# Graph layer: averaged message, layer norm, two adjacency convolutions with SiLU

A Trainium2 kernel in raw Bass, and a series of changes to it. Each change is traced through the code, then its result is given.

Sweep one walks 64 row pairs `v` (four column quarters of sixteen pairs): SP loads `raw1` slots, the tensor engine accumulates the message in `m_ps`, and the vector engine adds degrees in `dg` and takes the layer-norm statistics of the updated `x`. Sweep two walks 64 pieces of four units: the vector engine turns adjacency blocks, ACT rounds those of split units into `at_hi`, GpSimd or the vector engine writes the remainder `at_lo` through `lo3`, and the tensor engine accumulates groups in `dg`. Each pair of groups is copied to `nT`, multiplied by `w` into `m_ps`, and finished by `add_bias`, `silu` and, from round 4, `residual`. Because `sweep1.close()` precedes the sweep-two allocations, both sweeps use the same SBUF bytes. Counted waits on named semaphores order the engines, the DMAs and that reuse.

## The inputs

The reference program's inputs, by name, type and shape:

~~~text
x: float32 [4096, 128]
adj: float32 [4096, 4096]
L1_gnn_W: float32 [128, 128]
L1_gnn_b: float32 [128]
~~~

## The kernel

This version passes the check below.

~~~python
import concourse.bass as bass
from concourse import mybir
from contextlib import ExitStack
P = 128
N = 4096
NT = N // P
EPS = 1e-5
FLT_MAX = 3.4028234663852886e38
QUARTERS = 4
QC = N // QUARTERS
PAIRS = NT // 2
RAW1 = 5
RISE = 14
RING1 = 5
HEAD = ((0, 4), (4, 16), (16, 32))
WHOLE1 = (0, 1, 4, 7, 10, 13, 15)
WHOLE1_LAST = (0, 1, 4, 7, 10, 12, 13, 14, 15)
WHOLE1_FIRST = (0, 1, 2, 3, 4, 5, 7, 10, 13, 15)
LATE_ROWS = (2, 3, 5)
SPLIT_ROWS = (6, 8, 9, 11, 12, 14) + LATE_ROWS
NODES_AT = (3, 6, 9, 12)
SB = 32
BC = QC // (P // SB)
GROUP = 512
GB = GROUP // SB
GROUPS = N // GROUP
UC = 2
QU = 4
QT = QU * UC
WHOLE3 = (0, 5, 10, 15)
DVE_EVEN, DVE_ODD = (3, 13), (3, 8, 13)
DVE_LAG = 3
SPLIT3 = tuple(j for j in range(QUARTERS * QU) if j not in WHOLE3)
RAW3 = 4
TURN = 5
RING3 = 4
ORDER = (0, 1, 2, 3, 4, 5, 6, 7, 7, 6, 0, 1, 2, 3, 4, 5)
FIRST = ((0, 0), (0, 1), (0, 2), (1, 0), (1, 1), (1, 2), (0, 3), (1, 3))
PIECES = FIRST + tuple((n, q) for n in range(2, 2 * GROUPS) for q in range(QUARTERS))
SWEEP2 = GROUPS * QUARTERS
UNITS3 = QU * len(PIECES)
EARLY3 = (60, 61, 62, 63)
AHEAD3 = (1, 2)
PIECE0_SP, PIECE0_ACT = (53, 55), (53, 56)
KEPT = range(SWEEP2, SWEEP2 + RAW3)
STORE_AT = (47, 55, 63)
SP_BLOCKS, ACT_BLOCKS = (0, 1), (2, 3)
def build(nc, x_in, adj, w_in, b_in, out):
    f32, f32r = mybir.dt.float32, mybir.dt.float32r
    ALU, ACT = mybir.AluOpType, mybir.ActivationFunctionType
    x_tiles = x_in.rearrange("(t p) d -> p t d", p=P)
    adj_tiles = adj.rearrange("(t p) c -> p t c", p=P)
    adj_blocks = adj.rearrange("(t p) c -> p t c", p=SB)
    nodes = "(q b m c) d -> q b c m d"
    x_nodes = x_in.rearrange(nodes, q=QUARTERS, b=P // SB, m=QT, c=SB)
    out_nodes = out.rearrange(nodes, q=QUARTERS, b=P // SB, m=QT, c=SB)
    ctx = ExitStack()
    with ctx:
        def sb(name, shape, dt=f32, into=ctx):
            return into.enter_context(nc.sbuf_tensor(name, shape, dt))
        def ps(name, shape):
            return ctx.enter_context(nc.psum_tensor(name, shape, f32))
        def sem(name):
            return ctx.enter_context(nc.semaphore(name))
        x = sb("x", [P, NT, P])
        ident = sb("ident", [P, P])
        ones = sb("ones", [P, 2])
        consts = sb("consts", [P, 3])
        f2_hi = sb("f2_hi", [P, UC * len(SPLIT3), P], f32r)
        f2_lo = sb("f2_lo", [P, UC * len(SPLIT3), P], f32r)
        f2_w = sb("f2_w", [P, UC * len(WHOLE3), P])
        stats = sb("stats", [P, 16, 6])
        mv = sb("mv", [P, NT, 2])
        norm = sb("norm", [P, 4, NT])
        deg, inv_deg = sb("deg", [P, QT]), sb("inv_deg", [P, QT])
        sweep1, sweep2 = ExitStack(), ExitStack()
        a_hi = sb("a_hi", [P, RING1, QC], f32r, into=sweep1)
        a_lo = sb("a_lo", [P, RING1, QC], f32r, into=sweep1)
        h_hi = sb("h_hi", [P, 2 * len(SPLIT_ROWS), P], f32r, into=sweep1)
        h_lo = sb("h_lo", [P, 2 * len(SPLIT_ROWS), P], f32r, into=sweep1)
        raw1 = sb("raw1", [P, RAW1, 2, QC], into=sweep1)
        h = sb("h", [P, NT, P], into=sweep1)
        msgT = sb("msgT", [P, QC], into=sweep1)
        degs = sb("degs", [P, QC], into=sweep1)
        u = sb("u", [P, QT, P], into=sweep1)
        sweep1.close()
        raw3 = {n: sb(f"raw3_{n}", [P, GB, BC], into=sweep2) for n in (1, 2)}
        at_hi = sb("at_hi", [P, RING3, UC, GROUP], f32r, into=sweep2)
        at_lo = sb("at_lo", [P, RING3, UC, GROUP], f32r, into=sweep2)
        f3_hi = sb("f3_hi", [P, UC * len(SPLIT3), P], f32r, into=sweep2)
        f3_lo = sb("f3_lo", [P, UC * len(SPLIT3), P], f32r, into=sweep2)
        w = sb("w", [P, P], into=sweep2)
        bias = sb("bias", [P, P], into=sweep2)
        spare = sb("spare", [P, 256], into=sweep2)
        raw3[3] = sb("raw3_3", [P, GB, BC], into=sweep2)
        f3_w = sb("f3_w", [P, UC * len(WHOLE3), P], into=sweep2)
        nT = sb("nT", [P, 2, QC], into=sweep2)
        zs = sb("zs", [P, 2, QT, P], into=sweep2)
        raw3[0] = sb("raw3_0", [P, GB, BC], into=sweep2)
        turned = sb("turned", [P, TURN, UC, GROUP], into=sweep2)
        sweep2.close()
        m_ps = ps("m_ps", [P, QC])
        dg = ps("dg", [P, 2, QC])
        tp = ps("tp", [P, 2, 512])
        x_loaded = [sem(f"x_loaded{b}") for b in range(len(HEAD))]
        nodes_loaded = [sem(f"nodes_loaded{q}") for q in range(QUARTERS)]
        w_loaded, b_loaded = sem("w_loaded"), sem("b_loaded")
        consts_set, consts_ready = sem("consts_set"), sem("consts_ready")
        raw1_loaded = [sem(f"raw1_loaded{n}") for n in range(RAW1)]
        mv_ready = sem("mv_ready")
        norm_ready = sem("norm_ready")
        h_ready = sem("h_ready")
        h_lo_ready = sem("h_lo_ready")
        late_rounded = sem("late_rounded")
        hi1_done, lo1_done = sem("hi1_done"), sem("lo1_done")
        deg_added = sem("deg_added")
        degs_ready = sem("degs_ready")
        main1_done, rest1_done = sem("main1_done"), sem("rest1_done")
        half_done = sem("half_done")
        msgT_copied = sem("msgT_copied")
        msg_turned = sem("msg_turned")
        inv_ready = sem("inv_ready")
        u_ready = sem("u_ready")
        relu_done = sem("relu_done")
        h2_ready = sem("h2_ready")
        dve_step, act_step, pool_step = sem("dve_step"), sem("act_step"), sem("pool_step")
        raw3_loaded = [sem(f"raw3_loaded{n}") for n in range(RAW3)]
        t3_done = sem("t3_done")
        hi3_done = sem("hi3_done")
        lo3_pool, lo3_dve = sem("lo3_pool"), sem("lo3_dve")
        main3_done, rest3_done = sem("main3_done"), sem("rest3_done")
        n_copied = sem("n_copied")
        xw_done = sem("xw_done")
        z_ready = sem("z_ready")
        x1_split, x1_ready = sem("x1_split"), sem("x1_ready")
        silu_done = sem("silu_done")
        y_ready = sem("y_ready")
        y_out = [sem("y_out0"), sem("y_out1")]
        block = ctx.enter_context(nc.Block())
        def whole1(v):
            return v % PAIRS in {0: WHOLE1_FIRST, QUARTERS - 1: WHOLE1_LAST}.get(v // PAIRS, WHOLE1)
        splits1 = [v for v in range(QUARTERS * PAIRS) if not whole1(v)]
        def split1(v):
            return splits1.index(v)
        def split_before(v):
            return sum(s < v for s in splits1)
        def whole3(unit):
            return PIECES[unit // QU][1] * QU + unit % QU in WHOLE3
        splits3 = [unit for unit in range(UNITS3) if not whole3(unit)]
        def split3(unit):
            return splits3.index(unit)
        def by_dve(unit):
            n, q = PIECES[unit // QU]
            return q * QU + unit % QU in (DVE_ODD if n % 2 else DVE_EVEN)
        def wait_lo3(eng, unit):
            mine = [s for s in splits3 if by_dve(s) == by_dve(unit)]
            eng.wait_ge(lo3_dve if by_dve(unit) else lo3_pool, mine.index(unit) + 1)
        def lo3(eng, unit):
            s = split3(unit)
            eng.wait_ge(hi3_done, s + 1)
            if s == RING3 - 1:
                eng.wait_ge(main1_done, QUARTERS * PAIRS - 3)
                eng.wait_ge(deg_added, QUARTERS * PAIRS - 3)
            if s >= RING3:
                eng.wait_ge(rest3_done, s - RING3 + 1)
            return eng.tensor_tensor(at_lo[:, s % RING3], turned_tile(unit), at_hi[:, s % RING3].bitcast(f32),
                                     ALU.subtract)
        def turned_tile(unit):
            if by_dve(unit):
                return dg[:, 1, :].rearrange("p (m r) -> p m r", m=UC)
            return turned[:, unit % TURN]
        def last_unit(n):
            return max(QU * i + QU - 1 for i in range(len(PIECES)) if PIECES[i][0] == n)
        def first_unit(n):
            return min(QU * i for i in range(len(PIECES)) if PIECES[i][0] == n)
        def piece_loads(i):
            return i // RAW3 + (1 if i < SWEEP2 else 0)
        def pair_of(n):
            return n // 2
        def group_after(unit, later):
            ends = [n for n in range(2 * GROUPS) if last_unit(n) == unit - later]
            return ends[0] if ends else None
        def compact(tiles, kind):
            return UC * kind.index(tiles // UC) + tiles % UC
        def split_tiles(q):
            return sum(UC for j in SPLIT3 if j < q * QU)
        def turned_free(eng, unit):
            back = unit - TURN
            if by_dve(unit):
                earlier = [s for s in splits3 if by_dve(s) and s < unit]
                if earlier:
                    wait_lo3(eng, earlier[-1])
                else:
                    eng.wait_ge(degs_ready, QUARTERS)
            elif back >= 0:
                if whole3(back):
                    eng.wait_ge(main3_done, back + 1)
                else:
                    wait_lo3(eng, back)
        def raw3_free(eng, i):
            if i in (1, 2):
                eng.wait_ge(main1_done, splits1[-1] + 1)
                eng.wait_ge(lo1_done, 2 * len(splits1))
                eng.wait_ge(rest1_done, len(splits1))
            elif i == 3:
                eng.wait_ge(main1_done, QUARTERS * PAIRS - 4)
                eng.wait_ge(deg_added, QUARTERS * PAIRS - 4)
            elif i >= RAW3:
                eng.wait_ge(t3_done, QU * (i - RAW3 + 1))
        def load3(eng, i, blocks):
            n, q = PIECES[i]
            rows = slice(ORDER[n] * GB, (ORDER[n] + 1) * GB)
            raw3_free(eng, i)
            for b in blocks:
                eng.dma_start(raw3[i % RAW3][b * SB:(b + 1) * SB],
                              adj_blocks[:, rows, q * QC + b * BC:q * QC + (b + 1) * BC])\
                   .then_inc(raw3_loaded[i % RAW3], 16)
        def parts(r):
            return (0, 1) if r == GROUPS - 1 else (0,)
        def tiles(r, part):
            n = QT // len(parts(r))
            return slice(part * n, (part + 1) * n)
        def store(eng, r, part, blocks):
            q, m = ORDER[2 * r] // 2, tiles(r, part)
            eng.wait_ge(y_ready, r - QUARTERS + part + 1)
            for b in blocks:
                eng.dma_start(out_nodes[q, b][:, m], zs[b * SB:(b + 1) * SB, r % 2, m]).then_inc(y_out[r % 2], 16)
        def turned_nodes(dst, half=None):
            blocks = slice(0, P // SB) if half is None else slice(2 * half, 2 * half + 2)
            return dst.rearrange("p (m b c) -> p b m c", b=P // SB, c=SB)[:, blocks]
        def natural(src):
            return src.rearrange("p (b m c) -> p b m c", m=QT, c=SB)
        @block.sync
        def _(sp):
            def load1(v):
                q, k = v // PAIRS, v % PAIRS
                if v >= RAW1:
                    back = v - RAW1
                    sp.wait_ge(deg_added, back + 1)
                    if whole1(back):
                        sp.wait_ge(main1_done, back + 1)
                    else:
                        sp.wait_ge(lo1_done, 2 * split1(back) + 2)
                sp.dma_start(raw1[:, v % RAW1], adj_tiles[:, 2 * k:2 * k + 2, q * QC:(q + 1) * QC])\
                  .then_inc(raw1_loaded[v % RAW1], 16)
            for b, (lo, hi) in enumerate(HEAD):
                sp.dma_start(h[:, lo:hi], x_tiles[:, lo:hi]).then_inc(x_loaded[b], 16)
                load1(b)
            for v in range(len(HEAD), QUARTERS * PAIRS):
                load1(v)
                if v in PIECE0_SP:
                    load3(sp, 0, SP_BLOCKS[PIECE0_SP.index(v):][:1])
                if v % PAIRS in NODES_AT:
                    q, b = v // PAIRS, NODES_AT.index(v % PAIRS)
                    sp.dma_start(x[b * SB:(b + 1) * SB, q * QT:(q + 1) * QT], x_nodes[q, b])\
                      .then_inc(nodes_loaded[q], 16)
            for i in range(1, len(PIECES)):
                if i not in KEPT:
                    load3(sp, i, SP_BLOCKS)
                if i in STORE_AT:
                    store(sp, GROUPS // 2 + STORE_AT.index(i), 0, range(P // SB))
            for part in parts(GROUPS - 1):
                store(sp, GROUPS - 1, part, SP_BLOCKS)
            for r in (0, 1):
                sp.wait_ge(y_out[r], 16 * (P // SB) * sum(len(parts(n)) for n in range(QUARTERS + r, GROUPS, 2)))
        @block.tensor
        def _(pe):
            def main1(v, half):
                q, k = v // PAIRS, v % PAIRS
                cols = slice(half * 512, (half + 1) * 512)
                acc = m_ps[:, cols]
                if half == 0:
                    pe.wait_ge(raw1_loaded[v % RAW1], 16 * (v // RAW1 + 1))
                    if whole1(v):
                        pe.wait_ge(h_ready, 2 * k + 2)
                    else:
                        pe.wait_ge(h_lo_ready, SPLIT_ROWS.index(k) + 1)
                if k == 0 and q > 0:
                    pe.wait_ge(msgT_copied, 2 * (q - 1) + half + 1)
                for i in range(2):
                    first = k == 0 and i == 0
                    if whole1(v):
                        last = k == PAIRS - 1 and i == 1 and whole1(v - 1)
                        mm = pe.matmul(acc, h[:, 2 * k + i], raw1[:, v % RAW1, i, cols], start=first, stop=last)
                    else:
                        r, s = 2 * SPLIT_ROWS.index(k) + i, 2 * split1(v) + i
                        if half == 0:
                            pe.wait_ge(hi1_done, s + 1)
                        pe.matmul(acc, h_hi[:, r], a_hi[:, s % RING1, cols], start=first, stop=False)
                        mm = pe.matmul(acc, h_lo[:, r], a_hi[:, s % RING1, cols], start=False, stop=False)
                if half == 1:
                    mm.then_inc(main1_done, 1)
                elif k == PAIRS - 1 and whole1(v - 1):
                    mm.then_inc(half_done, 1)
            def rest1(v, half):
                k = v % PAIRS
                cols = slice(half * 512, (half + 1) * 512)
                for i in range(2):
                    r, s = 2 * SPLIT_ROWS.index(k) + i, 2 * split1(v) + i
                    if half == 0:
                        pe.wait_ge(lo1_done, s + 1)
                    mm = pe.matmul(m_ps[:, cols], h_hi[:, r], a_lo[:, s % RING1, cols], start=False,
                                   stop=k == PAIRS - 2 and i == 1)
                if half == 0 and k == PAIRS - 2:
                    mm.then_inc(half_done, 1)
                if half == 1:
                    mm.then_inc(rest1_done, 1)
            def pair1(v):
                before = v % PAIRS > 0 and not whole1(v - 1)
                if v % PAIRS == PAIRS - 1:
                    for half in range(2):
                        main1(v, half)
                        if before:
                            rest1(v - 1, half)
                else:
                    main1(v, 0)
                    main1(v, 1)
                    if before:
                        rest1(v - 1, 0)
                        rest1(v - 1, 1)
            def turn_message(q, part):
                if part == 0:
                    pe.wait_ge(degs_ready, q + 1)
                    pe.wait_ge(u_ready, 2 * q)
                    for m in range(QT):
                        mm = pe.matmul(tp[:, 1, m:m + 1], degs[:, m * P:(m + 1) * P],
                                       ones[:, 0:1], start=True, stop=True)
                    mm.then_inc(msg_turned, 1)
                    pe.wait_ge(msgT_copied, 2 * q + 2)
                else:
                    pe.wait_ge(inv_ready, q + 1)
                for m in range(QT // 2):
                    t = part * (QT // 2) + m
                    mm = pe.transpose(tp[:, part, m * P:(m + 1) * P], msgT[:, t * P:(t + 1) * P], ident[:, :])
                mm.then_inc(msg_turned, 1)
            def main3(unit):
                n, q = PIECES[unit // QU]
                j = q * QU + unit % QU
                f_hi, f_lo, f_w = (f2_hi, f2_lo, f2_w) if n < GROUPS else (f3_hi, f3_lo, f3_w)
                acc = dg[:, 0, (n % 2) * 512:(n % 2 + 1) * 512]
                first = unit == first_unit(n)
                if first and n < 2:
                    pe.wait_ge(degs_ready, QUARTERS)
                elif first:
                    pe.wait_ge(n_copied, n - 1)
                if n == 0 and unit % QU == 0:
                    pe.wait_ge(h2_ready, q + 1)
                if n == GROUPS and unit % QU == 0:
                    pe.wait_ge(x1_ready, q + 1)
                if whole3(unit):
                    pe.wait_ge(t3_done, unit + 1)
                    for c in range(UC):
                        mm = pe.matmul(acc, f_w[:, UC * WHOLE3.index(j) + c], turned[:, unit % TURN, c],
                                       start=first and c == 0, stop=False)
                else:
                    s, r = split3(unit) % RING3, UC * SPLIT3.index(j)
                    pe.wait_ge(hi3_done, split3(unit) + 1)
                    for c in range(UC):
                        pe.matmul(acc, f_hi[:, r + c], at_hi[:, s, c], start=first and c == 0, stop=False)
                        mm = pe.matmul(acc, f_lo[:, r + c], at_hi[:, s, c], start=False, stop=False)
                mm.then_inc(main3_done, 1)
            def rest3(unit):
                n, q = PIECES[unit // QU]
                s, r = split3(unit) % RING3, UC * SPLIT3.index(q * QU + unit % QU)
                f_hi = f2_hi if n < GROUPS else f3_hi
                wait_lo3(pe, unit)
                for c in range(UC):
                    mm = pe.matmul(dg[:, 0, (n % 2) * 512:(n % 2 + 1) * 512], f_hi[:, r + c], at_lo[:, s, c],
                                   start=False, stop=unit + 1 == last_unit(n) and c == UC - 1)
                mm.then_inc(rest3_done, 1)
            def xw(r):
                pe.wait_ge(n_copied, 2 * r + 2)
                pe.wait_ge(z_ready, r)
                if r == 0:
                    pe.wait_ge(w_loaded, 16)
                for part in parts(r):
                    for m in range(QT)[tiles(r, part)]:
                        mm = pe.matmul(m_ps[:, m * P:(m + 1) * P], nT[:, r % 2, m * P:(m + 1) * P], w[:, :],
                                       start=True, stop=True)
                    mm.then_inc(xw_done, 1)
            pe.wait_ge(consts_ready, 1)
            for _ in range(RISE):
                pe.matmul(tp[:, 0, 0:P], ident[:, :], ident[:, :], start=True, stop=True)
            for v in range(QUARTERS * PAIRS):
                pair1(v)
                if v >= PAIRS and v % PAIRS == 2:
                    turn_message(v // PAIRS - 1, 0)
                if v >= PAIRS and v % PAIRS == 9:
                    turn_message(v // PAIRS - 1, 1)
            for unit in range(UNITS3):
                main3(unit)
                if unit > 0 and not whole3(unit - 1):
                    rest3(unit - 1)
                if unit == 1:
                    turn_message(QUARTERS - 1, 0)
                if unit == 7:
                    turn_message(QUARTERS - 1, 1)
                ended = group_after(unit, 4)
                if ended is not None and ended % 2 == 1:
                    xw(pair_of(ended))
            xw(GROUPS - 1)
        @block.scalar
        def _(act):
            def relu(dst, src, t):
                return act.activation(dst, src, ACT.Relu, bias=norm[:, 3, t:t + 1], scale=norm[:, 2, t:t + 1])
            def norm_rows(k):
                for b in range(len(HEAD)):
                    if HEAD[b][0] == 2 * k:
                        act.wait_ge(norm_ready, b + 1)
                for t in (2 * k, 2 * k + 1):
                    if k in splits1:
                        relu(h_hi[:, 2 * SPLIT_ROWS.index(k) + t % 2], h[:, t], t)
                    relu(h[:, t], h[:, t], t).then_inc(h_ready, 1)
            def round_late(k):
                r = 2 * SPLIT_ROWS.index(k)
                act.wait_ge(h_ready, 2 * k + 2)
                act.activation(h_hi[:, r:r + 2], h[:, 2 * k:2 * k + 2], ACT.Copy).then_inc(late_rounded, 1)
            def hi1(v):
                act.wait_ge(raw1_loaded[v % RAW1], 16 * (v // RAW1 + 1))
                for i in range(2):
                    s = 2 * split1(v) + i
                    if s >= RING1:
                        act.wait_ge(main1_done, splits1[(s - RING1) // 2] + 1)
                        act.wait_ge(lo1_done, s - RING1 + 1)
                    act.activation(a_hi[:, s % RING1], raw1[:, v % RAW1, i], ACT.Copy).then_inc(hi1_done, 1)
            def copy_message(q):
                act.wait_ge(msg_turned, 3 * q)
                act.wait_ge(half_done, q + 1)
                act.activation(turned_nodes(msgT[:, :], 0), natural(m_ps[:, 0:512]), ACT.Copy).then_inc(msgT_copied, 1)
                act.wait_ge(main1_done, (q + 1) * PAIRS)
                act.wait_ge(rest1_done, split_before((q + 1) * PAIRS))
                act.activation(turned_nodes(msgT[:, :], 1), natural(m_ps[:, 512:1024]), ACT.Copy).then_inc(msgT_copied, 1)
            def relu2(q):
                act.wait_ge(norm_ready, len(HEAD) + q + 1)
                act.wait_ge(h2_ready, q)
                for m in range(QT):
                    t = q * QT + m
                    if t // UC in SPLIT3:
                        relu(f2_hi[:, compact(t, SPLIT3)], x[:, t], t)
                        ins = relu(u[:, compact(t, SPLIT3) - split_tiles(q)], x[:, t], t)
                    else:
                        ins = relu(f2_w[:, compact(t, WHOLE3)], x[:, t], t)
                ins.then_inc(relu_done, 1)
            def hi3(unit):
                s = split3(unit)
                act.wait_ge(t3_done, unit + 1)
                if s == 0:
                    act.wait_ge(main1_done, splits1[-1] + 1)
                    act.wait_ge(rest1_done, len(splits1))
                if s >= RING3:
                    act.wait_ge(main3_done, splits3[s - RING3] + 1)
                    wait_lo3(act, splits3[s - RING3])
                act.activation(at_hi[:, s % RING3], turned_tile(unit), ACT.Copy).then_inc(hi3_done, 1)
            def copy_n(n):
                r = pair_of(n)
                act.wait_ge(main3_done, last_unit(n) + 1)
                act.wait_ge(rest3_done, split3(last_unit(n) - 1) + 1)
                act.wait_ge(xw_done, r - 1) if r >= 2 else None
                half = ORDER[n] % 2
                act.activation(turned_nodes(nT[:, r % 2], half),
                               natural(dg[:, 0, (n % 2) * 512:(n % 2 + 1) * 512]), ACT.Copy).then_inc(n_copied, 1)
            def silu(r, part=0):
                z = zs[:, r % 2, tiles(r, part)]
                act.wait_ge(z_ready, r + part + 1)
                act.activation(z, z, ACT.Silu).then_inc(silu_done, 1)
            def x1_hi(r):
                act.wait_ge(silu_done, r + 1)
                for mm in range(QU):
                    j, tiles = r * QU + mm, slice(UC * mm, UC * mm + UC)
                    dst = f3_w if j in WHOLE3 else f3_hi
                    at = UC * (WHOLE3 if j in WHOLE3 else SPLIT3).index(j)
                    ins = act.activation(dst[:, at:at + UC], zs[:, r % 2, tiles], ACT.Copy)
                ins.then_inc(x1_split, 1)
            normed = 0
            for v in splits1:
                while normed < PAIRS and normed < v + 3:
                    norm_rows(normed)
                    normed += 1
                if v == splits1[split_before(PAIRS)]:
                    for late in LATE_ROWS:
                        round_late(late)
                if v >= PAIRS and v == splits1[split_before(v // PAIRS * PAIRS)]:
                    copy_message(v // PAIRS - 1)
                hi1(v)
                if v >= 2 * PAIRS and v == splits1[split_before(v // PAIRS * PAIRS)]:
                    relu2(v // PAIRS - 2)
                if v in PIECE0_ACT:
                    load3(act, 0, ACT_BLOCKS[PIECE0_ACT.index(v):][:1])
            load3(act, 1, ACT_BLOCKS)
            load3(act, 2, ACT_BLOCKS)
            for unit in AHEAD3:
                hi3(unit)
            relu2(QUARTERS - 2)
            copy_message(QUARTERS - 1)
            for unit in range(UNITS3):
                if not whole3(unit) and unit not in AHEAD3:
                    hi3(unit)
                i = unit // QU + RAW3 - 1
                if unit == 1:
                    load3(act, 3, ACT_BLOCKS)
                if unit % QU == 0 and RAW3 <= i < len(PIECES) and i not in KEPT:
                    load3(act, i, ACT_BLOCKS)
                if unit == 7:
                    act.dma_start(w[:, :], w_in).then_inc(w_loaded, 16)
                    act.dma_start(bias[:, :], b_in.rearrange("(a d) -> a d", a=1).to_broadcast([P, P]))\
                       .then_inc(b_loaded, 16)
                if unit == 17:
                    relu2(QUARTERS - 1)
                ended = group_after(unit, 4)
                if ended is not None:
                    copy_n(ended)
                ended = group_after(unit, 9)
                if ended is not None and ended % 2 == 1:
                    silu(pair_of(ended))
                    if ended < GROUPS:
                        x1_hi(pair_of(ended))
            copy_n(2 * GROUPS - 1)
            for part in parts(GROUPS - 1):
                silu(GROUPS - 1, part)
            for part in parts(GROUPS - 1):
                store(act, GROUPS - 1, part, ACT_BLOCKS)
        @block.vector
        def _(dve):
            count = [0]
            def step(ins):
                count[0] += 1
                ins.then_inc(dve_step, 1)
                dve.wait_ge(dve_step, count[0])
            def statistics(src, tiles, ready):
                dve.wait_ge(mv_ready, ready)
                for n, t in enumerate(tiles):
                    ins = dve.bn_stats(stats[:, n, :], src[:, t])
                step(ins)
                for n, t in enumerate(tiles):
                    ins = dve.bn_aggr(mv[:, t, :], stats[:, n, :])
                return ins
            def head(b):
                dve.wait_ge(x_loaded[b], 16)
                statistics(h, range(*HEAD[b]), b).then_inc(mv_ready, 1)
            def add_degrees(v):
                src = raw1[:, v % RAW1]
                dve.wait_ge(raw1_loaded[v % RAW1], 16 * (v // RAW1 + 1))
                if v % PAIRS == 0:
                    if v > 0:
                        dve.wait_ge(degs_ready, v // PAIRS)
                    dve.tensor_copy(dg[:, :, :], src).then_inc(deg_added, 1)
                else:
                    dve.wait_ge(deg_added, v)
                    dve.tensor_tensor(dg[:, :, :], src, dg[:, :, :], ALU.add).then_inc(deg_added, 1)
            def sum_degrees(q):
                dve.wait_ge(deg_added, (q + 1) * PAIRS)
                dve.wait_ge(msg_turned, 3 * q)
                total = turned_nodes(degs[:, :])
                step(dve.tensor_copy(total, natural(dg[:, 0, :])))
                dve.tensor_tensor(total, natural(dg[:, 1, :]), total, ALU.add).then_inc(degs_ready, 1)
            def invert(q):
                total, inv, finite = (tp[:, 1, n * QT:(n + 1) * QT] for n in range(3))
                clamped = deg[:, :]
                dve.wait_ge(msg_turned, 3 * q + 1)
                step(dve.reciprocal(inv, total))
                step(dve.tensor_scalar(clamped, inv, -FLT_MAX, FLT_MAX, ALU.max, ALU.min))
                step(dve.tensor_tensor(finite, inv, clamped, ALU.is_equal))
                dve.tensor_tensor(inv_deg[:, :], clamped, finite, ALU.mult).then_inc(inv_ready, 1)
            def add_message(q, part):
                dve.wait_ge(msg_turned, 3 * q + 2 + part)
                dve.wait_ge(inv_ready, q + 1)
                if part == 0:
                    dve.wait_ge(nodes_loaded[q], 16 * (P // SB))
                for m in range(QT // 2):
                    k = part * (QT // 2) + m
                    row = x[:, q * QT + k, :]
                    ins = dve.scalar_tensor_tensor(out=row, in0=tp[:, part, m * P:(m + 1) * P],
                                                   scalar=inv_deg[:, k:k + 1], in1=row, op0=ALU.mult, op1=ALU.add)
                ins.then_inc(u_ready, 1)
            def node_statistics(q, part):
                dve.wait_ge(u_ready, 2 * q + part + 1)
                k = q * QT + part * (QT // 2)
                ins = statistics(x, range(k, k + QT // 2), len(HEAD) + q)
                if part == 1:
                    ins.then_inc(mv_ready, 1)
            def turn3(unit):
                i, m = unit // QU, unit % QU * UC
                if unit % QU == 0:
                    dve.wait_ge(raw3_loaded[i % RAW3], 16 * (P // SB) * piece_loads(i))
                turned_free(dve, unit)
                src = raw3[i % RAW3][:, :, m * SB:(m + UC) * SB].rearrange("p t (m c) -> p m t c", c=SB)
                dst = turned_tile(unit).rearrange("p m (t r) -> p m t r", r=SB)
                dve.transpose(dst, src).then_inc(t3_done, 1)
            def add_bias(r, part=0):
                m = tiles(r, part)
                dve.wait_ge(xw_done, r + part + 1)
                if r == 0:
                    dve.wait_ge(b_loaded, 16)
                if 2 <= r < QUARTERS + 2:
                    dve.wait_ge(x1_ready, r - 1)
                elif r >= QUARTERS + 2:
                    dve.wait_ge(y_out[r % 2], 16 * (P // SB))
                dve.tensor_tensor(zs[:, r % 2, m], m_ps[:, :].rearrange("p (t d) -> p t d", d=P)[:, m],
                                  bias[:, :].rearrange("p (a d) -> p a d", a=1)
                                  .to_broadcast([P, QT // len(parts(r)), P]), ALU.add).then_inc(z_ready, 1)
            def residual(r, part=0):
                q, m = ORDER[2 * r] // 2, tiles(r, part)
                y = zs[:, r % 2, m]
                dve.wait_ge(silu_done, r + part + 1)
                dve.tensor_tensor(y, y, x[:, q * QT:(q + 1) * QT][:, m], ALU.add).then_inc(y_ready, 1)
            head(0)
            head(1)
            for v in range(QUARTERS * PAIRS):
                add_degrees(v)
                if v == 0:
                    head(2)
                q, k = v // PAIRS - 1, v % PAIRS
                if q >= 0:
                    if k == 7:
                        invert(q)
                    if k == 8:
                        add_message(q, 0)
                    if k == 9:
                        node_statistics(q, 0)
                    if k == 12:
                        add_message(q, 1)
                    if k == 13:
                        node_statistics(q, 1)
                if k == PAIRS - 1:
                    sum_degrees(q + 1)
                if v in EARLY3:
                    turn3(EARLY3.index(v))
            last = QUARTERS - 1
            for unit in range(len(EARLY3), UNITS3):
                turn3(unit)
                if unit == 7:
                    invert(last)
                if unit == 8:
                    add_message(last, 0)
                if unit == 9:
                    node_statistics(last, 0)
                if unit == 12:
                    add_message(last, 1)
                if unit == 13:
                    node_statistics(last, 1)
                if by_dve(unit - DVE_LAG):
                    lo3(dve, unit - DVE_LAG).then_inc(lo3_dve, 1)
                ended = group_after(unit, 9)
                if ended is not None and ended % 2 == 1:
                    add_bias(pair_of(ended))
                ended = group_after(unit, 14)
                if ended is not None and ended % 2 == 1 and ended >= GROUPS:
                    residual(pair_of(ended))
            for unit in range(UNITS3 - DVE_LAG, UNITS3):
                if by_dve(unit):
                    lo3(dve, unit).then_inc(lo3_dve, 1)
            for part in parts(GROUPS - 1):
                add_bias(GROUPS - 1, part)
            for part in parts(GROUPS - 1):
                residual(GROUPS - 1, part)
        @block.gpsimd
        def _(pool):
            for n, value in enumerate((EPS, -1.0, -0.5)):
                pool.memset(consts[:, n:n + 1], value)
            pool.memset(ones[:, :], 1.0)
            pool.memset(ident[:, :], 0.0).then_inc(consts_set, 1)
            pool.wait_ge(consts_set, 1)
            pool.affine_select(out=ident[:, :], in_=ident[:, :], compare_op=ALU.not_equal, fill=1.0,
                               base=0, pattern=[[-1, P]], channel_multiplier=1).then_inc(consts_ready, 1)
            def scale_shift(lo, hi, n):
                eps, minus, power = (consts[:, m:m + 1].to_broadcast([P, hi - lo]) for m in range(3))
                pool.wait_ge(mv_ready, n + 1)
                pool.tensor_tensor(norm[:, 0, lo:hi], mv[:, lo:hi, 1], eps, ALU.add)
                pool.tensor_tensor(norm[:, 1, lo:hi], mv[:, lo:hi, 0], minus, ALU.mult).then_inc(pool_step, 1)
                pool.wait_ge(pool_step, 2 * n + 1)
                pool.tensor_tensor(norm[:, 2, lo:hi], norm[:, 0, lo:hi], power, ALU.pow).then_inc(pool_step, 1)
                pool.wait_ge(pool_step, 2 * n + 2)
                pool.tensor_tensor(norm[:, 3, lo:hi], norm[:, 1, lo:hi], norm[:, 2, lo:hi], ALU.mult)\
                    .then_inc(norm_ready, 1)
            def lo_h(k):
                r = 2 * SPLIT_ROWS.index(k)
                pool.wait_ge(h_ready, 2 * k + 2)
                if k in LATE_ROWS:
                    pool.wait_ge(late_rounded, LATE_ROWS.index(k) + 1)
                pool.tensor_tensor(h_lo[:, r:r + 2], h[:, 2 * k:2 * k + 2], h_hi[:, r:r + 2].bitcast(f32),
                                   ALU.subtract).then_inc(h_lo_ready, 1)
            def lo1(v):
                for i in range(2):
                    s = 2 * split1(v) + i
                    pool.wait_ge(hi1_done, s + 1)
                    if s >= RING1:
                        pool.wait_ge(rest1_done, (s - RING1) // 2 + 1)
                    pool.tensor_tensor(a_lo[:, s % RING1], raw1[:, v % RAW1, i], a_hi[:, s % RING1].bitcast(f32),
                                       ALU.subtract).then_inc(lo1_done, 1)
            def lo_h2(q):
                tiles = slice(split_tiles(q), split_tiles(q + 1))
                pool.wait_ge(relu_done, q + 1)
                pool.tensor_tensor(f2_lo[:, tiles], u[:, 0:split_tiles(q + 1) - split_tiles(q)],
                                   f2_hi[:, tiles].bitcast(f32), ALU.subtract).then_inc(h2_ready, 1)
            def lo_x1(r):
                pool.wait_ge(x1_split, r + 1)
                split = [mm for mm in range(QU) if r * QU + mm in SPLIT3]
                for mm in split:
                    at = UC * SPLIT3.index(r * QU + mm)
                    ins = pool.tensor_tensor(f3_lo[:, at:at + UC], zs[:, r % 2, UC * mm:UC * mm + UC],
                                             f3_hi[:, at:at + UC].bitcast(f32), ALU.subtract)
                ins.then_inc(x1_ready, 1)
            for b, (lo, hi) in enumerate(HEAD):
                scale_shift(lo, hi, b)
            for v in splits1:
                q, k = v // PAIRS, v % PAIRS
                if q == 0:
                    lo_h(k)
                if v == splits1[split_before(PAIRS)]:
                    for late in LATE_ROWS:
                        lo_h(late)
                lo1(v)
                if q >= 1 and k == 14:
                    scale_shift((q - 1) * QT, q * QT, len(HEAD) + q - 1)
                if q >= 2 and k == 3:
                    lo_h2(q - 2)
            scale_shift((QUARTERS - 2) * QT, (QUARTERS - 1) * QT, len(HEAD) + QUARTERS - 2)
            for unit in AHEAD3:
                lo3(pool, unit).then_inc(lo3_pool, 1)
            lo_h2(QUARTERS - 2)
            for unit in range(UNITS3):
                if not whole3(unit) and not by_dve(unit) and unit not in AHEAD3:
                    lo3(pool, unit).then_inc(lo3_pool, 1)
                if unit == 15:
                    scale_shift((QUARTERS - 1) * QT, NT, len(HEAD) + QUARTERS - 1)
                if unit == 18:
                    lo_h2(QUARTERS - 1)
                ended = group_after(unit, 10)
                if ended is not None and ended % 2 == 1 and ended < GROUPS:
                    lo_x1(pair_of(ended))
_INS = ["x", "adj", "L1_gnn_W", "L1_gnn_b"]
def kernel(**inputs):
    import numpy as _np
    import concourse.bacc as _bacc
    from concourse import mybir as _mybir
    from concourse.bass_utils import run_bass_kernel_spmd as _run
    nc = _bacc.Bacc("TRN2", target_bir_lowering=False, num_devices=1)
    arrays, args = {}, []
    for name in _INS:
        a = _np.ascontiguousarray(inputs[name])
        arrays[f"in_{name}_dram"] = a
        args.append(nc.dram_tensor(f"in_{name}_dram", a.shape, _mybir.dt.from_np(a.dtype), kind="ExternalInput").ap())
    args.append(nc.dram_tensor("out_dram", (N, P), _mybir.dt.float32, kind="ExternalOutput").ap())
    build(nc, *args)
    r = _run(nc, [arrays], core_ids=[0])
    return r.results[0]["out_dram"]
~~~

## The check

Each version is built for the chip and then run in the instruction-level simulator with its race detector on. The run must end, and the outputs must be finite and agree with the reference within bounds. A version can fail by a data race (a PSUM bank conflict among them), a semaphore race, a deadlock, NaN or inf, wrong values, a read of memory that it has not written, or a refusal by the build. The simulator fills memory that was never written with NaN and refuses most reads of bytes that still belong to an earlier tile.

## Change 1, to the kernel above

~~~diff
--- before.py
+++ after.py
@@ -64,6 +64,8 @@
             return ctx.enter_context(nc.semaphore(name))
         x = sb("x", [P, NT, P])
         ident = sb("ident", [P, P])
+        w = sb("w", [P, P])
+        bias = sb("bias", [P, P])
         ones = sb("ones", [P, 2])
         consts = sb("consts", [P, 3])
         f2_hi = sb("f2_hi", [P, UC * len(SPLIT3), P], f32r)
@@ -87,12 +89,10 @@
         raw3 = {n: sb(f"raw3_{n}", [P, GB, BC], into=sweep2) for n in (1, 2)}
         at_hi = sb("at_hi", [P, RING3, UC, GROUP], f32r, into=sweep2)
         at_lo = sb("at_lo", [P, RING3, UC, GROUP], f32r, into=sweep2)
+        spare = sb("spare", [P, 512], into=sweep2)
+        raw3[3] = sb("raw3_3", [P, GB, BC], into=sweep2)
         f3_hi = sb("f3_hi", [P, UC * len(SPLIT3), P], f32r, into=sweep2)
         f3_lo = sb("f3_lo", [P, UC * len(SPLIT3), P], f32r, into=sweep2)
-        w = sb("w", [P, P], into=sweep2)
-        bias = sb("bias", [P, P], into=sweep2)
-        spare = sb("spare", [P, 256], into=sweep2)
-        raw3[3] = sb("raw3_3", [P, GB, BC], into=sweep2)
         f3_w = sb("f3_w", [P, UC * len(WHOLE3), P], into=sweep2)
         nT = sb("nT", [P, 2, QC], into=sweep2)
         zs = sb("zs", [P, 2, QT, P], into=sweep2)
~~~

The change allocates `w` and `bias` in the outer context, enlarges `spare`, and places `spare` and `raw3_3` ahead of `f3_hi` and `f3_lo`. Two things are to be checked: whether the SBUF allocations alive together still fit in a partition, and whether the waits in `raw3_free` for piece 3 cover the last use of every sweep-one byte that `raw3_3` now overlies.

Outside the sweeps the kernel holds 46,804 bytes per partition: `x` 16,384, `ident` 512, `f2_hi` and `f2_lo` 12,288 each, `f2_w` 4,096, and 1,236 in small tensors. Sweep one is closed before sweep two, whose tensors sum to 165,888. The diff adds 1,024 outside. Inside, `w` and `bias` take 1,024 away and `spare` gives 1,024 back. The set alive together becomes 47,828 + 165,888 = 213,716 bytes.

The Trainium skill's SBUF page puts a partition at about 208 KiB, 212,992 bytes, once the DMA scratch is taken from 224 KiB. `turned`, allocated last, needs 20,480 and finds no more than 19,756.

From the sweep base, `raw3_3` now spans 67,584 to 83,968. `raw1` starts at 59,392 with 8,192 per slot, so these bytes are slots 1 and 2, last read for pairs 61 and 62. For piece 3, `raw3_free` asks `main1_done` and `deg_added` for 60, which covers pairs 0 to 59. That is a second fault, a race, but allocation precedes every instruction, so the build refuses the kernel first.

Verdict: the build refuses it.

Result: the version was refused by the build.

~~~text
AssertionError: ran out of SBUF while allocating tensor turned (dt.float32[128, 5, 2, 512]); need 20480B, have 19552B (base=209792, top=229344)
  line 744, in kernel: build(nc, *args)
  line 100, in build: turned = sb("turned", [P, TURN, UC, GROUP], into=sweep2)
  line 60, in sb: return into.enter_context(nc.sbuf_tensor(name, shape, dt))
~~~

## Change 2, to the kernel above

~~~diff
--- before.py
+++ after.py
@@ -646,9 +646,6 @@
                 ended = group_after(unit, 14)
                 if ended is not None and ended % 2 == 1 and ended >= GROUPS:
                     residual(pair_of(ended))
-            for unit in range(UNITS3 - DVE_LAG, UNITS3):
-                if by_dve(unit):
-                    lo3(dve, unit).then_inc(lo3_dve, 1)
             for part in parts(GROUPS - 1):
                 add_bias(GROUPS - 1, part)
             for part in parts(GROUPS - 1):
~~~

The change removes the vector engine's closing loop, which calls `lo3` for those of the last `DVE_LAG` units that `by_dve` selects. Two things are to be checked: whether the main loop's call with `unit - DVE_LAG` reaches every unit that `by_dve` selects, and whether every `lo3_dve` count that `rest3` awaits through `wait_lo3` is reached before the last `copy_n` needs `rest3_done`.

`PIECES` has 64 entries, so `UNITS3` is 256. The main loop runs `unit` from 4 to 255 and calls `lo3` for `unit - DVE_LAG`, which covers 1 to 252. Units 253, 254 and 255 belong to piece 63, with `n` 15 and `q` 3, so their indices are 13, 14 and 15. `DVE_ODD` is `(3, 8, 13)`, which selects unit 253. Its `lo3` is no longer issued.

Eight even groups give two vector units each and eight odd groups three, 40 in all. The vector engine now brings `lo3_dve` to 39. Index 13 is not in `WHOLE3`, so at unit 254 the tensor engine calls `rest3(253)`, whose `wait_lo3` asks for `mine.index(unit) + 1` = 40, and it stops there.

`main3(255)` follows that wait, so `main3_done` stays at 255 while `copy_n(15)` on ACT needs 256. `n_copied` then never reaches 16 for `xw(7)`. The vector engine waits in `add_bias(7)` for `xw_done` 8, `y_ready` stays at 3, and SP's `store` of round 7, part 0, needs 4. All four engines stand still: a deadlock.

Verdict: it deadlocks.

Result: the version deadlocked.

~~~text
DeadlockException: Deadlock detected!
simulate(): machine quiescent with 21 timeline(s) still parked — deadlock:
  Core 0: PE is stuck at I-3134 (Matmult, kernel.py:368): lo3_dve (Sem144) is 39 and must be >= 40. Everything found on this core that adds to it has run; DVE I-5716 (TensorTensor, kernel.py:166) is the last in program order.
  Core 0: PL is stuck at I-6491 (EventSemaphore, just after kernel.py:166): barrier_Pool_Activation_PE_DVE_SP_gather (Sem96) is 0 and must be >= 4. ACT I-6482 (Drain, just after kernel.py:227) would add 1, but comes 9 instructions after I-4542, where ACT is stuck; 3 more instructions would add to it.
[cut]
~~~

## Change 3, to the kernel above

~~~diff
--- before.py
+++ after.py
@@ -220,6 +220,8 @@
         def tiles(r, part):
             n = QT // len(parts(r))
             return slice(part * n, (part + 1) * n)
+        def m_tiles(r, part):
+            return m_ps[:, :].rearrange("p (t d) -> p t d", d=P)[:, tiles(r, part)]
         def store(eng, r, part, blocks):
             q, m = ORDER[2 * r] // 2, tiles(r, part)
             eng.wait_ge(y_ready, r - QUARTERS + part + 1)
@@ -371,6 +373,8 @@
             def xw(r):
                 pe.wait_ge(n_copied, 2 * r + 2)
                 pe.wait_ge(z_ready, r)
+                if r > QUARTERS:
+                    pe.wait_ge(y_ready, r - QUARTERS)
                 if r == 0:
                     pe.wait_ge(w_loaded, 16)
                 for part in parts(r):
@@ -462,7 +466,8 @@
             def silu(r, part=0):
                 z = zs[:, r % 2, tiles(r, part)]
                 act.wait_ge(z_ready, r + part + 1)
-                act.activation(z, z, ACT.Silu).then_inc(silu_done, 1)
+                dst = z if r < QUARTERS else m_tiles(r, part)
+                act.activation(dst, z, ACT.Silu).then_inc(silu_done, 1)
             def x1_hi(r):
                 act.wait_ge(silu_done, r + 1)
                 for mm in range(QU):
@@ -638,8 +643,6 @@
                     add_message(last, 1)
                 if unit == 13:
                     node_statistics(last, 1)
-                if by_dve(unit - DVE_LAG):
-                    lo3(dve, unit - DVE_LAG).then_inc(lo3_dve, 1)
                 ended = group_after(unit, 9)
                 if ended is not None and ended % 2 == 1:
                     add_bias(pair_of(ended))
~~~

The change sends `silu` output to `m_ps` from round `QUARTERS` on, adds a `y_ready` wait to `xw`, and removes the vector main loop's `lo3` call. Two things are to be checked: whether `residual` reads the buffer that holds the output of `silu`, and whether every unit that `by_dve` selects still gets its `at_lo` and its `lo3_dve` increment.

`residual` still sets `y = zs[:, r % 2, m]` and adds `x` to it. From round 4 `silu` writes `m_tiles(r, part)` instead, so `zs` keeps the sum that `add_bias` wrote. Rounds 4 to 7 would store values without the SiLU, a fault of values. The vector engine calls `residual(4)` only at unit 173.

`lo3_dve` is incremented by the vector engine alone, and the only remaining call stands in the closing loop, after unit 255. Unit 3 has index 3, which `DVE_EVEN` selects, so its `at_lo` is not written in the main loop. At unit 4 the tensor engine issues `main3(4)` and then `rest3(3)`, whose `wait_lo3` needs `lo3_dve` at 1. The count is 0.

The vector engine stops too. In `turn3(8)`, `turned_free` takes `back` = 3, finds it not `whole3`, and calls `wait_lo3(eng, back)`, again `lo3_dve` at 1. It thus waits for an increment that stands later in its own program. The circle closes at unit 8, long before the wrong `residual`: a deadlock.

Verdict: it deadlocks.

Result: the version deadlocked.

~~~text
DeadlockException: Deadlock detected!
simulate(): machine quiescent with 41 timeline(s) still parked — deadlock:
  core 0 I-1347: parked on DeviceAcquire { device: Engine { engine: PE, component: WAIT_STAGE }, role: OTHER, parts: DeviceParts { mask: 65535, mode: 0 } }
  core 0 I-1347: parked on SemWait { wait: SyncWait { sync_type: semaphore, id: 144, ant_name: Some("lo3_dve"), wait_mode: sem_ge_imm, wait_value: Some(1), wait_reg: None }, receive_overhead_ns: 29 }
  core 0 I-1348: parked on DeviceAcquire { device: Engine { engine: PE, component: WAIT_STAGE }, role: OTHER, parts: DeviceParts { mask: 65535, mode: 0 } }
  core 0 I-1350: parked on DeviceAcquire { device: Engine { engine: PE, component: WAIT_STAGE }, role: OTHER, parts: DeviceParts { mask: 65535, mode: 0 } }
[cut]
~~~

## Change 4, to the kernel above

~~~diff
--- before.py
+++ after.py
@@ -220,6 +220,8 @@
         def tiles(r, part):
             n = QT // len(parts(r))
             return slice(part * n, (part + 1) * n)
+        def m_tiles(r, part):
+            return m_ps[:, :].rearrange("p (t d) -> p t d", d=P)[:, tiles(r, part)]
         def store(eng, r, part, blocks):
             q, m = ORDER[2 * r] // 2, tiles(r, part)
             eng.wait_ge(y_ready, r - QUARTERS + part + 1)
@@ -371,6 +373,8 @@
             def xw(r):
                 pe.wait_ge(n_copied, 2 * r + 2)
                 pe.wait_ge(z_ready, r)
+                if r > QUARTERS:
+                    pe.wait_ge(y_ready, r - QUARTERS)
                 if r == 0:
                     pe.wait_ge(w_loaded, 16)
                 for part in parts(r):
@@ -462,7 +466,8 @@
             def silu(r, part=0):
                 z = zs[:, r % 2, tiles(r, part)]
                 act.wait_ge(z_ready, r + part + 1)
-                act.activation(z, z, ACT.Silu).then_inc(silu_done, 1)
+                dst = z if r < QUARTERS else m_tiles(r, part)
+                act.activation(dst, z, ACT.Silu).then_inc(silu_done, 1)
             def x1_hi(r):
                 act.wait_ge(silu_done, r + 1)
                 for mm in range(QU):
@@ -595,14 +600,14 @@
                     dve.wait_ge(x1_ready, r - 1)
                 elif r >= QUARTERS + 2:
                     dve.wait_ge(y_out[r % 2], 16 * (P // SB))
-                dve.tensor_tensor(zs[:, r % 2, m], m_ps[:, :].rearrange("p (t d) -> p t d", d=P)[:, m],
+                dve.tensor_tensor(zs[:, r % 2, m], m_tiles(r, part),
                                   bias[:, :].rearrange("p (a d) -> p a d", a=1)
                                   .to_broadcast([P, QT // len(parts(r)), P]), ALU.add).then_inc(z_ready, 1)
             def residual(r, part=0):
                 q, m = ORDER[2 * r] // 2, tiles(r, part)
-                y = zs[:, r % 2, m]
                 dve.wait_ge(silu_done, r + part + 1)
-                dve.tensor_tensor(y, y, x[:, q * QT:(q + 1) * QT][:, m], ALU.add).then_inc(y_ready, 1)
+                dve.tensor_tensor(zs[:, r % 2, m], m_tiles(r, part), x[:, q * QT:(q + 1) * QT][:, m], ALU.add)\
+                   .then_inc(y_ready, 1)
             head(0)
             head(1)
             for v in range(QUARTERS * PAIRS):
~~~

The change makes `silu` write to `m_ps` from round `QUARTERS` on, makes `residual` read it there and write `zs`, and adds a `y_ready` wait to `xw`. Two things are to be checked: whether `silu` writes tiles of `m_ps` only after `add_bias` has read them, and whether `xw` overwrites `m_ps` only after the previous round's `residual` has read it.

`add_bias` reads `m_tiles(r, part)` and increments `z_ready` once per part, reaching `r + part + 1`. `silu` waits for that same count before it writes those tiles. Round 7 has two parts of four tiles, 2,048 bytes each, one PSUM bank per part. `silu(7, 0)` can therefore write the first bank while `add_bias(7, 1)` reads the second without a collision. Every write follows its read.

`residual` waits for `silu_done` at `r + part + 1`, then reads `m_ps` as its only PSUM input and writes `zs`, which `silu` has finished reading. It raises `y_ready` to 1, 2 and 3 for rounds 4, 5 and 6. `xw(r)` with `r` of 5, 6 and 7 waits for `r - QUARTERS`, also 1, 2 and 3, so the previous `residual` has read both banks. For `m_ps`, round 4 needs only `z_ready` at 4, because `silu(3)` writes `zs`.

The new wait closes no circle. `xw(5)` stands at tensor unit 195, and `residual(4)` at vector unit 173 needs `silu(4)` from ACT unit 168. Before `xw(5)`, `main3(195)` has already waited for `turn3(195)`, which the vector engine issues after `residual(4)`. For `xw(6)` the units are 227 and 205, and `xw(7)` follows the loop. Both places hold.

Verdict: it passes the check.

Result: the version passed the check.
